# A change to a kernel

A Trainium2 kernel in raw Bass. Each change is traced through the code before it is run; then its result is given, and at the end why.

## The inputs

The reference program's inputs, by name, type and shape:

~~~text
L0_attn_x: float32 [16, 256, 128]
L0_attn_w_norm: float32 [128]
L0_attn_W_in: float32 [128, 384]
L0_attn_lambda_log: float32 [128]
L0_attn_W_out: float32 [128, 128]
L0_ffn_weight: float32 [128, 128]
L0_ffn_disha: float32 [64, 128]
L1_attn_time_mix_k: float32 [128]
L1_attn_time_mix_v: float32 [128]
L1_attn_time_mix_r: float32 [128]
L1_attn_time_decay: float32 [128]
L1_attn_time_first: float32 [128]
L1_attn_Wk: float32 [128, 128]
L1_attn_Wv: float32 [128, 128]
L1_attn_Wr: float32 [128, 128]
L1_attn_Wo: float32 [128, 128]
L1_attn_ln_w: float32 [128]
L1_attn_ln_b: float32 [128]
L1_ffn_ln1_w: float32 [128]
L1_ffn_ln1_b: float32 [128]
L1_ffn_ln2_w: float32 [128]
L1_ffn_ln2_b: float32 [128]
L1_ffn_conv_w: float32 [128, 1, 3]
L1_ffn_attn_w: float32 [128, 384]
L1_ffn_proj_w: float32 [128, 128]
L1_ffn_router_w: float32 [128, 4]
L1_ffn_expert_wv: float32 [4, 128, 1024]
L1_ffn_expert_proj: float32 [4, 512, 128]
~~~

## The kernel

This version passes the check below. Parts that the changes do not touch are left out, as marked.

~~~python
from contextlib import ExitStack
import concourse.bass as bass
from concourse import mybir
# ... lines 4 to 9 stand in the diff
ds = bass.ds
P = 128
B, T, C = 16, 256, 128
TOK = B * T
NT = TOK // P
CH = 512
NCH = TOK // CH
TPC = CH // P
SPC = CH // T
# ... lines 19 to 24 stand in the diff
K_PART = (0, 1, 2, 0, 1, 0)
MAX_ROW = 96
LANES = 4
PARAMS = ["w_norm", "lambda_log", "mix_k", "mix_v", "mix_r", "decay", "first", "ln_w", "ln_b",
          "ln1_w", "ln1_b", "ln2_w", "ln2_b", "conv0", "conv1", "conv2"]
GROUPS = ((0, 0, 4), (0, 4, 4), (1, 0, 8), (0, 8, 4), (0, 12, 4), (1, 8, 8))
NG = len(GROUPS)
NS = 12
class Signal:
    def __init__(self, sem, per=1):
        self.sem, self.per = sem, per
    def start(self, eng):
        eng.sem_inc(self.sem, 2 * self.per)
    def done(self, c, n=None):
        return (c + 2) * self.per + (self.per if n is None else n)
    def freed(self, c):
        return (c + 1) * self.per
class Fixed:
    def __init__(self, sem):
        self.sem = sem
class Lanes:
    def __init__(self, sems, per):
        self.sems, self.per = sems, per
    def start(self, eng):
        for s in self.sems:
            eng.sem_inc(s, self.per)
    def wait_done(self, eng, u, turn):
        eng.wait_ge(self.sems[u], (turn + 2) * self.per)
    def wait_freed(self, eng, u, turn):
        eng.wait_ge(self.sems[u], (turn + 1) * self.per)
def run_steps(eng, n, step, lag, period=2):
    lo = (lag + period - 1) // period * period
    hi = lo + (n - lo) // period * period
    def fixed(s):
        step(s, lambda l: (s - l, (s - l) % period, (s - l) // period), lambda l: 0 <= s - l < n)
    for s in range(lo):
        fixed(s)
    if hi > lo:
        with eng.Fori(0, (hi - lo) // period) as i:
            for w in range(lo, lo + period):
                step(i * period + w,
                     lambda l: (i * period + (w - l), (w - l) % period, i + (w - l) // period),
# ... lines 67 to 75 stand in the diff
                part(c, c % 2, c // 2)
def in_turn(eng, n, parts, period=2):
    def step(s, at, live):
        for lag, part in parts:
            if live(lag):
# ... lines 81 to 90 stand in the diff
        def sem(name):
            return ctx.enter_context(nc.semaphore(name))
        def signal(name, per=1):
            return Signal(sem(name), per)
        X = sb("X", [P, NT, C])
        XRES = sb("XRES", [P, NT, C])
        Y = sb("Y", [P, NT, C])
        V = sb("V", [P, NT, C])
        XA = V
        bn = sb("bn", [P, NT, 6])
        mean, var, half = (sb(k, [P, NT]) for k in ("mean", "var", "half"))
# ... lines 102 to 113 left out
        W_proj = sb("W_proj", [P, C])
        W_router = sb("W_router", [P, E])
        ident = sb("ident", [P, P])
        ident_b = sb("ident_b", [P, P], BF16)
        rope = sb("rope", [P, 2, T])
        masks = sb("masks", [P, 2, P])
        masks_b = sb("masks_b", [P, 2, 4, P], BF16)
        pick = sb("pick", [P, E])
# ... lines 122 to 125 left out
        ones = sb("ones", [P, T])
        xs = sb("xs", [P, 2, TPC, C])
        xT = sb("xT", [P, 2, CH])
        ta, tr, gv, ga, rv, uu, y = (sb(k, [P, 2, CH]) for k in ("ta", "tr", "gv", "ga", "rv", "uu", "y"))
# ... lines 130 to 132 left out
        hc = ga
        rot = mix
        full, rem = rv, uu
        kq = Y[:].rearrange("p n c -> p (n c)").bitcast(BF16)[:, 0:2 * 2 * 3 * CH].rearrange(
# ... lines 137 to 144 stand in the diff
        Pt = mix[:].rearrange("p u n t -> p (u n t)")[:, 0:2048].rearrange("p (u n) -> p u n", u=2)
        M = sb("M", [P, 2, 2, H])
        mp = hp[:].rearrange("p u s t -> p (u s t)").bitcast(BF16)[0:H, 0:LANES * 2 * T].rearrange(
# ... lines 148 to 163 stand in the diff
        prep_act = sem("prep_act")
        prep_pool = sem("prep_pool")
        N_POOL = 7
        stat_v = sem("stat_v")
        s_xs = signal("s_xs")
        s_new = signal("s_new")
        s_res = signal("s_res")
        s_tr = signal("s_tr")
        s_xT = signal("s_xT")
        s_out = signal("s_out")
        s_mmA = signal("s_mmA", 3)
        s_actA = signal("s_actA", 5)
# ... lines 176 to 180 left out
        s_mmC = signal("s_mmC", 3)
        s_sig = signal("s_sig")
        s_kvC = signal("s_kvC", 4)
        s_conv = signal("s_conv", 3)
        s_mmD = signal("s_mmD", 5)
        s_rot = signal("s_rot", 4)
        s_full = signal("s_full", 2)
        s_hi = signal("s_hi", 4)
        s_lo = signal("s_lo", 4)
        s_v = signal("s_v")
        s_st = Lanes([sem(f"s_st{u}") for u in range(2)], 32)
        s_ldst = Lanes([sem(f"s_ldst{u}") for u in range(LANES)], 16 * 12)
        s_mrow = Lanes([sem(f"s_mrow{u}") for u in range(LANES)], 32)
        s_use = signal("s_use")
        s_S = signal("s_S", NS)
        s_max = signal("s_max", NS)
        s_mT = signal("s_mT")
        s_mp = signal("s_mp", 2)
        s_ST = signal("s_ST", NG)
        s_exp = signal("s_exp", NG)
        s_pv = signal("s_pv", NG)
        s_yr = signal("s_yr", 2)
        s_yT = signal("s_yT", 2)
# ... lines 204 to 225 stand in the diff
            for s in (s_st, s_ldst, s_mrow):
                s.start(sp)
            for c in range(NCH):
                sp.dma_start(X[:, c * TPC:(c + 1) * TPC, :], x_tiles[:, c * TPC:(c + 1) * TPC, :])\
                  .then_inc(ld_x[c], 16)
            def store_parts(c, u, turn):
                for n in range(2):
# ... lines 233 to 238 stand in the diff
                           max(s_ST.per * (b - LANES + 3), 1))
                for n, (dst, split) in enumerate(((QS, Q_PART), (KS, K_PART))):
                    for k, part in enumerate(split):
                        sp.dma_start(
                            dst[D * k:D * (k + 1), u, :, :],
                            qk_dram[n, part, :, ds(b * T, T)].rearrange("(h d) t -> d h t", d=D),
                        ).then_inc(s_ldst.sems[u], 16)
            def max_rows(b, u, turn):
                sp.wait_ge(s_mp.sem, s_mp.done(b))
                for r in range(2):
                    sp.dma_start(QS[MAX_ROW + r:MAX_ROW + r + 1, u, :, :], mp[:, u, r, :])\
                      .then_inc(s_mrow.sems[u], 16)
# ... lines 251 to 264 stand in the diff
            for s in (s_rv, s_dif, s_vx, s_full, s_sum):
                s.start(pool)
            fills = ((ones[:], 1.0), (hp[:], 0.0), (stack_q[:], 0.0), (stack_k[:], 0.0), (Vx[:], 0.0),
                     (KS[MAX_ROW:MAX_ROW + 2, :, :, :], 1.0), (Vx[:, :, :, :, D:D + 1], 1.0))
            for n, (to, value) in enumerate(fills):
                if n:
                    pool.wait_ge(prep_pool, n)
                pool.memset(to, value).then_inc(prep_pool, 1)
            def gates(c, u, turn):
                pool.wait_ge(s_actA.sem, s_actA.done(c, 5))
                pool.wait_ge(s_uu.sem, s_uu.freed(c))
                pool.tensor_tensor(rv[:, u, :], tr[:, u, :], gv[:, u, :], ALU.mult).then_inc(s_rv.sem, 1)
            def shift(c, u, turn):
                pool.wait_ge(s_xT.sem, s_xT.done(TR0["C"] + c))
# ... lines 279 to 288 left out
            def spread_values(b, u, turn):
                pool.wait_ge(s_pv.sem, s_pv.freed(b))
                for kb in range(2):
                    ins = pool.tensor_copy(
                        Vx[:, u % 2, kb, :, 0:D],
                        V[:, ds(b * 2 + kb, 1), :].rearrange("p o (h d) -> p (o h) d", h=H))
                ins.then_inc(s_vx.sem, 1)
            pool.wait_ge(s_v.sem, s_v.done(NCH - 1))
            in_turn(pool, B, [(0, spread_values)])
            def add_streams(c, u, turn):
# ... lines 299 to 314 stand in the diff
            nc.scalar.activation(lam[:, 0:1], par("lambda_log"), ACT.Tanh, scale=0.5).then_inc(prep_act, 1)
            nc.scalar.activation(dec[:, 0:1], par("decay"), ACT.Tanh, scale=0.5).then_inc(prep_act, 1)
            def copy_turned(stage, users):
                def part(c, u, turn):
                    act.wait_ge(s_tr.sem, s_tr.done(TR0[stage] + c))
                    for sig, value in users:
                        act.wait_ge(sig.sem, value(c))
                    nc.scalar.copy(xT[:, u, :], ps[:, 0, :]).then_inc(s_xT.sem, 1)
                return part
            def scale_turned(stage, dst, w, b, users):
                def part(c, u, turn):
                    act.wait_ge(s_tr.sem, s_tr.done(TR0[stage] + c))
                    for sig, value in users:
                        act.wait_ge(sig.sem, value(c))
                    src, to = ps[:, 0, :], dst[:, u]
                    if dst is hp:
                        src, to = src.rearrange("p (s t) -> p s t", s=SPC), hp[:, u, :, 2:T + 2]
                    nc.scalar.activation(to, src, ACT.Identity, bias=par(b), scale=par(w)).then_inc(s_xT.sem, 1)
                return part
# ... lines 334 to 364 left out
            def attend(s, at, live):
# ... lines 366 to 368 left out
                for g in range(NG):
                    act.wait_ge(s_ST.sem, s_ST.done(b, g + 1))
                    act.wait_ge(s_pv.sem, s_pv.done(b, g - 1))
                    nc.scalar.activation(Pt[:, g % 2, :].rearrange("p (k n) -> p k n", k=2),
                                         ps[:, 2 + 2 * (g % 2):4 + 2 * (g % 2), :], ACT.Exp,
                                         scale=SCALE).then_inc(s_exp.sem, 1)
                    if g in (3, 5):
                        half = 0 if g == 3 else 1
                        act.wait_ge(s_pv.sem, s_pv.done(b, 3 * half + 3))
                        act.wait_ge(s_yT.sem, s_yT.done(b, half - 1))
# ... lines 379 to 399 stand in the diff
            def take_stats(src, c):
                for j in range(TPC):
                    dve.bn_stats(bn[:, tiles(c, j), :].rearrange("p o s -> p (o s)"),
                                 src[:, tiles(c, j), :].rearrange("p o c -> p (o c)"))
            links = [0]
            def link(*made):
                links[0] += 1
                made[-1].then_inc(stat_v, 1)
                dve.wait_ge(stat_v, links[0])
            def factors(stage, part):
# ... lines 410 to 431 left out
                    link(dve.scalar_tensor_tensor(out=r, in0=w, scalar=1.5, in1=r, op0=ALU.add, op1=ALU.mult))
                if stage in "AC":
                    link(dve.tensor_scalar(rp1[:, t], r1[:, t], 1.0, None, ALU.add),
                         dve.tensor_tensor(mr[:, t], mean[:, t], r1[:, t], ALU.mult))
# ... lines 436 to 445 stand in the diff
                        return
                    for j in range(TPC):
                        x = source[stage][:, tiles(c, j), :].rearrange("p o c -> p (o c)")
                        to = XRES[:, tiles(c, j), :].rearrange("p o c -> p (o c)")
                        if stage == "D":
                            ins = dve.tensor_scalar(to, x, mean[:, tiles(c, j)], r1[:, tiles(c, j)],
                                                    ALU.subtract, ALU.mult)
                        else:
                            ins = dve.tensor_scalar(to, x, rp1[:, tiles(c, j)], mr[:, tiles(c, j)],
                                                    ALU.mult, ALU.subtract)
                    ins.then_inc(s_res.sem, 1)
                return part
            def add_product(stage):
                k0 = NEW0[stage]
                to = XA if stage == "F" else X
                def part(c, u, turn):
                    dve.wait_ge(s_out.sem, s_out.done(k0 + c))
                    kept = X if stage == "B" else XRES
                    if stage != "B":
                        dve.wait_ge(s_res.sem, s_res.done(RES0[stage] + c))
                    dve.tensor_tensor(to[:, ds(c * TPC, TPC), :], ps[:, 7, :].rearrange("p (t c) -> p t c", t=TPC),
# ... lines 467 to 474 stand in the diff
                take_stats(X, c)
                if (c + 1) % (NCH // 2) == 0:
                    factors("A", c // (NCH // 2))
            dve.wait_ge(ld_w, 16 * N_W)
            dve.wait_ge(prep_act, 3)
            dve.wait_ge(prep_pool, 1)
            dve.tensor_scalar(W_in[:], W_in[:], par("w_norm"), None, ALU.mult).then_inc(prep, 1)
            dve.tensor_scalar(lam[:, 1:2], lam[:, 0:1], -0.5, -0.5, ALU.mult, ALU.add).then_inc(prep, 1)
            dve.tensor_scalar(dec[:, 1:2], dec[:, 0:1], 0.5, 0.5, ALU.mult, ALU.add).then_inc(prep, 1)
            dve.wait_ge(prep, 3)
            dve.tensor_scalar(W_out[:], W_out[:], lam[:, 1:2], None, ALU.mult).then_inc(prep, 1)
# ... lines 486 to 494 left out
                dve.wait_ge(s_out.sem, s_out.freed(NEW0["A"] + c))
# ... lines 496 to 521 left out
                dve.wait_ge(s_out.sem, s_out.freed(NEW0["C"] + c))
                dve.tensor_tensor(y[:, u, :], sk[:, u, :], rg[:, u, :], ALU.mult).then_inc(s_kvC.sem, 1)
            def convolve(c, u, turn):
                dve.wait_ge(s_xT.sem, s_xT.done(TR0["D"] + c))
# ... lines 526 to 541 left out
            def low_parts(c, u, turn):
                s_st.wait_freed(dve, u, turn)
                for n in range(2):
                    dve.wait_ge(s_hi.sem, s_hi.done(c, 2 * n + 1))
                    dve.tensor_tensor(rem[:, n, :], full[:, n, :], kq[:, u, n, 0, :], ALU.subtract)\
                        .then_inc(s_lo.sem, 1)
                    dve.wait_ge(s_hi.sem, s_hi.done(c, 2 * n + 2))
                    dve.tensor_tensor(kq[:, u, n, 2, :], rem[:, n, :], kq[:, u, n, 1, :], ALU.subtract)\
                        .then_inc(s_lo.sem, 1)
            dense([("A", 0, scale_inputs("A")), ("A", 2, recur), ("A", 3, add_product("A")),
                   ("B", 0, scale_inputs("B")), ("B", 1, add_product("B")),
                   ("C", 0, scale_inputs("C")), ("C", 1, mixes), ("C", 2, states), ("C", 3, add_product("C")),
                   ("D", 0, scale_inputs("D")), ("D", 1, convolve), ("D", 2, rotations), ("D", 2, low_parts)])
# ... lines 555 to 560 stand in the diff
                    dve.wait_ge(s_mT.sem, s_mT.freed(b))
                if n < 4:
                    to, src = M[:, u, 0, 4 * n:4 * n + 4], ps[:, n % 2, :].rearrange("p (h k) -> p h k", h=4)
                else:
                    h = 2 * (n - 4)
                    to, src = M[:, u, 1, h:h + 2], ps[:, n % 2, :].rearrange("p (h k) -> p h k", h=2)
                dve.tensor_reduce(to, src, AX_X, ALU.max).then_inc(s_max.sem, 1)
            def normalise(b, half):
                u = half
                dve.wait_ge(s_yT.sem, s_yT.done(b, half + 1))
# ... lines 571 to 580 left out
            def minus_max(b, u, turn):
# ... lines 582 to 585 left out
                dve.scalar_tensor_tensor(out=mp[:, u, 1, :], in0=ps[0:H, 7, 0:T], scalar=-1.0,
                                         in1=mp[:, u, 0, :], op0=ALU.mult, op1=ALU.subtract)\
                    .then_inc(s_mp.sem, 1)
            def attend(s, at, live):
                for n in range(NS):
                    if live(0):
                        b, u, _ = at(0)
                        maximum(b, u % 2, n)
                    if n == 2 and live(2):
                        normalise(at(2)[0], 1)
                if live(1):
                    normalise(at(1)[0], 0)
# ... lines 598 to 658 stand in the diff
                k0 = NEW0[stage]
                def part(c, u, turn_):
                    ready(c)
                    pe.wait_ge(s_new.sem, s_new.done(k0 + c - 1))
                    for j in range(TPC):
                        ins = pe.matmul(ps[:, 7, j * C:(j + 1) * C], a[:, u, j * P:(j + 1) * P], w[:],
                                        start=(j == 0), stop=True, skip_group_check=True)
                    ins.then_inc(s_out.sem, 1)
                return part
            pe.wait_ge(ld_w, 16 * N_W)
            pe.wait_ge(prep, 7)
            def project_a(c, u, turn_):
                pe.wait_ge(s_xT.sem, s_xT.done(TR0["A"] + c))
# ... lines 672 to 682 left out
            def project_d(c, u, turn_):
# ... lines 684 to 692 left out
                ins.then_inc(s_mmD.sem, 1)
            def weights_there(c, u, turn_):
                if c == 0:
                    pe.wait_ge(ld_w2, 16 * N_W2)
            dense([("A", 0, turn("A")), ("A", 1, project_a),
                   ("A", 3, product("A", y, W_out, lambda c: pe.wait_ge(s_y.sem, s_y.done(c)))),
                   ("B", 0, turn("B")),
                   ("B", 1, product("B", xT, W_ffn, lambda c: pe.wait_ge(s_xT.sem, s_xT.done(TR0["B"] + c)))),
# ... lines 701 to 707 stand in the diff
                if n < 4:
                    pe.matmul(bank, ident_b[:], masks_b[:, 0].rearrange("p k c -> p (k c)"), start=True, stop=False,
                              skip_group_check=True)
                    for k in range(4):
                        ins = pe.matmul(bank[:, k * P:(k + 1) * P], QS[0:MAX_ROW, lane, 4 * n + k, 0:P],
                                        KS[0:MAX_ROW, lane, 4 * n + k, 0:P], start=False, stop=True,
                                        skip_group_check=True)
# ... lines 715 to 759 left out
            def attend(s, at, live):
# ... lines 761 to 765 left out
                for g in range(NG):
# ... lines 767 to 773 left out
                    if live(1):
# ... lines 775 to 779 left out
                        if g == 4:
                            pe.wait_ge(s_mp.sem, s_mp.done(b1))
                            turn_outputs(b1, 0)
                    if g == 4 and live(0):
                        b0, lane0, _ = at(0)
                        pe.wait_ge(s_max.sem, s_max.done(b0))
                        if live(1):
                            pe.wait_ge(s_yn.sem, s_yn.done(b1, 1))
                        for q in range(2):
                            ins = pe.transpose(ps[0:H, 7, q * P:(q + 1) * P], M[:, lane0 % 2, q, :], ident[:])
                        ins.then_inc(s_mT.sem, 1)
# ... lines 791 to 830 stand in the diff
    import concourse.bacc as bacc
    from concourse.bass_utils import run_bass_kernel_spmd as run
    g = {k: np.asarray(v) for k, v in inputs.items()}
    L1 = "L1_attn_"
    F = "L1_ffn_"
# ... lines 836 to 841 left out
    freq = (1.0 / np.float32(10000.0) ** (np.arange(0, D, 2, dtype=np.float32) / np.float32(D))).astype(np.float32)
    angle = np.arange(T, dtype=np.float32)[:, None] * freq[None, :]
    angle = np.concatenate([angle, angle], 1).T
# ... lines 845 to 850 stand in the diff
        "params": np.stack(columns, 1),
        "w_in": g["L0_attn_W_in"], "w_out": g["L0_attn_W_out"], "w_ffn": g["L0_ffn_weight"].T,
# ... lines 853 to 862 stand in the diff
    for name, a in arrays.items():
        a = np.ascontiguousarray(a)
        data[f"in_{name}"] = a
# ... lines 866 to 870 left out
~~~

## The check

Each version is built for the chip and then run in the instruction-level simulator with its race detector on. The run must end, and the outputs must be finite and agree with the reference within bounds. A version can fail by a data race, a semaphore race, a deadlock, NaN or inf, wrong values, a read of memory that it has not written, or a refusal by the build. The simulator fills memory that was never written with NaN and refuses most reads of bytes that still belong to an earlier tile. The race detector takes semaphore waits and drains, with what follows from them, as order. Queue order serves between TensorE's matmuls and transposes, except in the row-tile case below; on another engine it does not order a compute instruction's write after an earlier compute instruction's read, whatever the distance. It also counts as data races, when nothing orders them, two engines on one PSUM bank and 32-partition quadrant, reads included; two matmuls from different row tiles of one tiling mode into one bank and quadrant; and two Pool instructions in which different Q7 cores both read or both write the same 16 partitions, the cores being counted from each operand's start partition. A wait on an engine's compute instruction covers its earlier compute instructions. Most reads of SBUF or PSUM bytes last written under another tensor's name are refused, padding included.

## Change 1, to the kernel above

~~~diff
--- before.py
+++ after.py
@@ -4,6 +4,7 @@
 F32 = mybir.dt.float32
 BF16 = mybir.dt.bfloat16
 I32 = mybir.dt.int32
+U32 = mybir.dt.uint32
 ALU = mybir.AluOpType
 ACT = mybir.ActivationFunctionType
 AX_X = mybir.AxisListType.X
@@ -19,6 +20,10 @@
 H, D = 16, 8
 E, FF = 4, 512
 FB = FF // P
+GROUPS_G = 2
+GT = NT // GROUPS_G
+GB = GT + E - 1
+NB = GROUPS_G * GB
 LN_EPS, RMS_EPS = 1e-5, 1e-6
 SCALE = float(D) ** -0.5
 Q_PART = (0, 0, 0, 1, 1, 2)
@@ -67,9 +72,9 @@
                      lambda l: True)
     for s in range(hi, n + lag):
         fixed(s)
-START = {"A": 0, "B": NCH + 2, "C": 2 * NCH + 2, "D": 3 * NCH + 4}
+START = {"A": 0, "B": NCH + 2, "C": 2 * NCH + 2, "D": 3 * NCH + 4, "F": 0, "G": NCH // GROUPS_G + 1}
 def dense(parts):
-    for s in range(START["D"] + NCH + 2):
+    for s in range(START["D"] + NCH + 3):
         for stage, lag, part in parts:
             c = s - START[stage] - lag
             if 0 <= c < NCH:
@@ -81,10 +86,12 @@
                 part(*at(lag))
     run_steps(eng, n, step, max(lag for lag, _ in parts), period)
 def model_kernel(nc, x_in, params_in, w_in, w_out, w_ffn, disha2, w_kvr, w_o, w_qk, w_v, w_proj,
-                 w_router, w_up, w_down, ident_in, rope_in, mask_in, pick_in, out):
+                 w_router, w_up, w_down, ident_in, rope_in, mask_in, pick_in, before_in, block_in, out):
     x_tiles = x_in.rearrange("(n p) c -> p n c", p=P)
     out_tiles = out.rearrange("(n p) c -> p n c", p=P)
     qk_dram = nc.dram_tensor("qk_parts", [2, 3, P, TOK], BF16, kind="Internal").ap()
+    sorted_in = nc.dram_tensor("sorted_in", [NB * P, C], F32, kind="Internal").ap()
+    sorted_out = nc.dram_tensor("sorted_out", [NB * P, C], F32, kind="Internal").ap()
     with ExitStack() as ctx:
         def sb(name, shape, dt=F32):
             return ctx.enter_context(nc.sbuf_tensor(name, shape, dt))
@@ -137,8 +144,8 @@
             "p (u n a t) -> p u n a t", u=2, n=2, a=3)
         stack_q = sb("stack_q", [P, LANES * H * T // 2])
         QS = stack_q[:].bitcast(BF16).rearrange("p (l h t) -> p l h t", l=LANES, h=H)
-        W_up = stack_q[:, 0:E * 2 * FF].rearrange("p (e f) -> p e f", e=E)
-        W_down = stack_q[:, E * 2 * FF:E * 3 * FF].rearrange("p (e f c) -> p e f c", e=E, f=FB)
+        W_up = stack_q[:, 0:E * 2 * FF]
+        W_down = stack_q[:, E * 2 * FF:E * 3 * FF]
         stack_k = sb("stack_k", [P, LANES * H * T // 2])
         KS = stack_k[:].bitcast(BF16).rearrange("p (l h t) -> p l h t", l=LANES, h=H)
         Vx = sb("Vx", [P, 2, 2, H, 32])
@@ -148,16 +155,41 @@
             "h (l r t) -> h l r t", l=LANES, r=2)
         yr = xs[:].rearrange("p u t c -> p u (t c)")
         rden = sb("rden", [P, 2, 2, 2, 4])
-        lmax, smax = (sb(k, [P, TPC]) for k in ("lmax", "smax"))
-        eq, pk, oh = (sb(k, [P, TPC, E]) for k in ("eq", "pk", "oh"))
-        sg, glu = ta, tr
+        HN = Y
+        used = [0]
+        def late(*shape):
+            n = 1
+            for k in shape:
+                n *= k
+            a = stack_k[:, used[0]:used[0] + n]
+            used[0] += n
+            if len(shape) == 1:
+                return a
+            names = "abc"[:len(shape)]
+            return a.rearrange(f"p ({' '.join(names)}) -> p {' '.join(names)}",
+                               **{k: v for k, v in zip(names, shape)})
+        hs = late(LANES, C)
+        hT, yo = late(2, C), late(2, C)
+        xTg, sg, glu, gT = ta, tr, gv, ga
+        before = sb("before", [P, P])
+        before_b, ones_b = (sb(k, [P, P], BF16) for k in ("before_b", "ones_b"))
+        block_at = sb("block_at", [P, NB])
+        logits, pk, oh, at4 = (late(NT, E) for _ in range(4))
+        oh_b = late(NT * E // 2).bitcast(BF16).rearrange("p (t e) -> p t e", e=E)
+        lmax, smax, posf = (late(NT) for _ in range(3))
+        pos = late(NT).bitcast(U32)
+        cum = late(E, GT)
+        padded_i = late(E).bitcast(I32)
+        padded, ends, starts = (late(E) for _ in range(3))
+        expf = late(NB)
+        exp_i = late(NB).bitcast(I32)
         ps = ctx.enter_context(nc.psum_tensor("ps", [P, 8, 512], F32))
         def par(name):
             k = PARAMS.index(name)
             return params[:, k:k + 1]
         ld_x = [sem(f"ld_x{c}") for c in range(NCH)]
         ld_w = sem("ld_w")
-        N_W, N_W2 = 6, 9
+        N_W, N_W2 = 6, 11
         ld_w2 = sem("ld_w2")
         ld_e = sem("ld_e")
         prep = sem("prep")
@@ -204,22 +236,27 @@
         s_rden = signal("s_rden", 2)
         s_yn = signal("s_yn", 2)
         s_vx = signal("s_vx")
-        s_yc = signal("s_yc")
         s_sum = signal("s_sum")
-        s_rt = signal("s_rt")
-        s_oh = signal("s_oh", 5)
-        s_up = signal("s_up", 2 * E * FB)
-        s_silu = signal("s_silu", E * FB)
-        s_glu = signal("s_glu", E * FB)
-        s_dn = signal("s_dn", E * FB)
-        s_acc = signal("s_acc", E)
+        zeroed = sem("zeroed")
+        s_turnG, s_xTG, s_rt, s_lg = (signal(k) for k in ("s_turnG", "s_xTG", "s_rt", "s_lg"))
+        s_cnt = sem("s_cnt")
+        route_v = sem("route_v")
+        scattered = [sem(f"scattered{g}") for g in range(GROUPS_G)]
+        gathered = [sem(f"gathered{c}") for c in range(NCH)]
+        s_hs = Lanes([sem(f"s_hs{u}") for u in range(LANES)], 16)
+        s_yo = Lanes([sem(f"s_yo{u}") for u in range(2)], 16)
+        s_bT, s_hT, s_up, s_silu, s_glu, s_gT, s_gTc, s_dn, s_yc = (
+            signal(k) for k in ("s_bT", "s_hT", "s_up", "s_silu", "s_glu", "s_gT", "s_gTc", "s_dn", "s_yc"))
+        s_fin = sem("s_fin")
         stored = sem("stored")
         XS0 = {k: NCH * n for n, k in enumerate("ABCDG")}
-        TR0 = {k: NCH * n for n, k in enumerate("ABCDFG")}
+        TR0 = {k: NCH * n for n, k in enumerate("ABCDF")}
         RES0 = {k: NCH * n for n, k in enumerate("ACF")}
         NEW0 = {k: NCH * n for n, k in enumerate("ABCF")}
         TWICE = "ACD"
         source = {"A": X, "B": X, "C": X, "D": X, "G": XA}
+        ONE_HOT = [6 + g * (17 + E) for g in range(GROUPS_G)]
+        ROUTED = [17 + g * (17 + E) for g in range(GROUPS_G)]
         block = ctx.enter_context(nc.Block())
         @block.sync
         def _(sp):
@@ -233,6 +270,8 @@
                     sp.wait_ge(s_lo.sem, s_lo.done(c, 2 * n + 2))
                     sp.dma_start(qk_dram[n, :, :, ds(c * CH, CH)].rearrange("a p t -> p a t"),
                                  kq[:, u, n, :, :]).then_inc(s_st.sems[u], 16)
+            sp.wait_ge(prep_pool, 4)
+            sp.dma_start(sorted_in.rearrange("(p n) c -> p (n c)", p=P), stack_q[:, 0:NB * C]).then_inc(zeroed, 16)
             dense([("D", 2, store_parts)])
             def load_stack(b, u, turn):
                 sp.wait_ge(s_ST.sem, s_ST.per * (b - LANES + 3) if not isinstance(b, int) else
@@ -251,14 +290,29 @@
             for u in range(2):
                 s_st.wait_done(sp, u, NCH // 2 - 1)
             sp.wait_ge(prep_pool, N_POOL)
+            sp.wait_ge(zeroed, 16)
             in_turn(sp, B, [(0, load_stack), (2, max_rows)], LANES)
             sp.wait_ge(s_ST.sem, s_ST.done(B - 1))
             sp.dma_start(W_up, w_up).then_inc(ld_e, 16)
             sp.dma_start(W_down, w_down).then_inc(ld_e, 16)
-            def store_out(c, u, turn):
-                sp.wait_ge(s_acc.sem, s_acc.done(c))
-                sp.dma_start(out_tiles[:, ds(c * TPC, TPC), :], XRES[:, ds(c * TPC, TPC), :]).then_inc(stored, 16)
-            in_turn(sp, NCH, [(0, store_out)])
+            def load_block(k, u, turn):
+                sp.wait_ge(s_bT.sem, s_bT.done(k - LANES) if not isinstance(k, int) else max(k - LANES + 3, 1))
+                sp.dma_start(hs[:, u, :], sorted_in[ds(k * P, P), :]).then_inc(s_hs.sems[u], 16)
+            def store_block(k, u, turn):
+                sp.wait_ge(s_yc.sem, s_yc.done(k))
+                sp.dma_start(sorted_out[ds(k * P, P), :], yo[:, u % 2, :]).then_inc(s_yo.sems[u % 2], 16)
+            def blocks(s, at, live):
+                if live(0):
+                    load_block(*at(0))
+                if live(3):
+                    store_block(*at(3))
+            for g in range(GROUPS_G):
+                sp.wait_ge(scattered[g], 16 * GT)
+            run_steps(sp, NB, blocks, 3, LANES)
+            for c in range(NCH):
+                sp.wait_ge(s_fin, c + 1)
+                sp.dma_start(out_tiles[:, c * TPC:(c + 1) * TPC, :], XRES[:, c * TPC:(c + 1) * TPC, :])\
+                  .then_inc(stored, 16)
             sp.wait_ge(stored, 16 * NCH)
         @block.gpsimd
         def _(pool):
@@ -299,16 +353,34 @@
                 pool.wait_ge(s_new.sem, s_new.done(NEW0["F"] + c))
                 pool.tensor_tensor(XRES[:, ds(c * TPC, TPC), :], X[:, ds(c * TPC, TPC), :],
                                    XA[:, ds(c * TPC, TPC), :], ALU.add).then_inc(s_sum.sem, 1)
-            in_turn(pool, NCH, [(0, add_streams)])
+            dense([("F", 1, add_streams)])
+            for g in range(GROUPS_G):
+                if g == 0:
+                    pool.wait_ge(zeroed, 16)
+                pool.wait_ge(route_v, ROUTED[g])
+                for t in range(g * GT, (g + 1) * GT):
+                    pool.indirect_dma_start(
+                        out=sorted_in, out_offset=bass.IndirectOffsetOnAxis(ap=pos[:, t:t + 1], axis=0),
+                        in_=HN[:, t, :], in_offset=None).then_inc(scattered[g], 16)
+            for g in range(GROUPS_G):
+                for u in range(2):
+                    k = (g + 1) * GB
+                    pool.wait_ge(s_yo.sems[u], 16 * (1 + (k + 1 - u) // 2))
+                for t in range(g * GT, (g + 1) * GT):
+                    pool.indirect_dma_start(
+                        out=X[:, t, :], out_offset=None, in_=sorted_out,
+                        in_offset=bass.IndirectOffsetOnAxis(ap=pos[:, t:t + 1], axis=0))\
+                        .then_inc(gathered[t // TPC], 16)
         @block.scalar
         def _(act):
-            for s in (s_xT, s_actA, s_sig, s_hi, s_v, s_exp, s_yr, s_yc, s_silu):
+            for s in (s_xT, s_actA, s_sig, s_hi, s_v, s_exp, s_yr, s_xTG, s_lg, s_hT, s_silu, s_gTc):
                 s.start(act)
             for n, (dst, src) in enumerate((
                     (params[:], params_in), (W_in[:], w_in), (ident[:], ident_in), (W_out[:], w_out),
                     (W_ffn[:], w_ffn), (DISHA[:], disha2), (W_kvr[:], w_kvr), (W_o[:], w_o),
                     (W_qk[:], w_qk), (W_v[:], w_v), (W_proj[:], w_proj), (W_router[:], w_router),
-                    (rope[:], rope_in), (masks[:], mask_in), (pick[:], pick_in))):
+                    (rope[:], rope_in), (masks[:], mask_in), (pick[:], pick_in),
+                    (before[:], before_in), (block_at[:], block_in))):
                 act.dma_start(dst, src).then_inc(ld_w if n < N_W else ld_w2, 16)
             act.wait_ge(ld_w, 16 * N_W)
             nc.scalar.activation(first[:], par("first"), ACT.Exp).then_inc(prep_act, 1)
@@ -379,21 +451,34 @@
                         nc.scalar.copy(yr[:, half, :], ps[:, 6, :]).then_inc(s_yr.sem, 1)
             run_steps(act, B, attend, 1)
             out_f = lambda c: s_out.freed(NEW0["F"] + c)
-            def take_outputs(c, u, turn):
-                act.wait_ge(s_tr.sem, s_tr.freed(TR0["F"] + c))
-                nc.scalar.copy(xs[:, u], Y[:, ds(c * TPC, TPC), :]).then_inc(s_yc.sem, 1)
-            act.wait_ge(s_yn.sem, s_yn.done(B - 1))
-            in_turn(act, NCH, [(0, take_outputs), (1, copy_turned("F", [(s_out, out_f)]))])
-            def act_g(c, u, turn):
-                for n in range(E * FB):
-                    act.wait_ge(s_up.sem, s_up.done(c, 2 * n + 1))
-                    act.wait_ge(s_glu.sem, s_glu.done(c, n - 1))
-                    nc.scalar.activation(sg[:, n % 2, :], ps[:, 2 + n % 2, :], ACT.Silu).then_inc(s_silu.sem, 1)
-            in_turn(act, NCH, [(0, scale_turned("G", xT, "ln2_w", "ln2_b", [(s_up, s_up.freed)])), (1, act_g)])
+            def scale_g(c, u, turn):
+                act.wait_ge(s_turnG.sem, s_turnG.done(c))
+                act.wait_ge(s_rt.sem, s_rt.freed(c))
+                nc.scalar.activation(xTg[:, u, :], ps[:, 1, :], ACT.Identity, bias=par("ln2_b"),
+                                     scale=par("ln2_w")).then_inc(s_xTG.sem, 1)
+            def take_logits(c, u, turn):
+                act.wait_ge(s_rt.sem, s_rt.done(c))
+                nc.scalar.copy(logits[:, c * TPC:(c + 1) * TPC, :],
+                               ps[:, 2 + u, 0:TPC * E].rearrange("p (t e) -> p t e", t=TPC)).then_inc(s_lg.sem, 1)
+            dense([("F", 0, copy_turned("F", [(s_out, out_f)])), ("G", 0, scale_g), ("G", 1, take_logits)])
+            def block_in_(k, u, turn):
+                act.wait_ge(s_bT.sem, s_bT.done(k))
+                act.wait_ge(s_up.sem, s_up.freed(k))
+                nc.scalar.activation(hT[:, u, :], ps[:, 0, 0:P], ACT.Identity, bias=par("ln2_b"),
+                                     scale=par("ln2_w")).then_inc(s_hT.sem, 1)
+            def block_silu(k, u, turn):
+                act.wait_ge(s_up.sem, s_up.done(k))
+                act.wait_ge(s_glu.sem, s_glu.freed(k))
+                nc.scalar.activation(sg[:, u, :], ps[:, 1 + u, :], ACT.Silu).then_inc(s_silu.sem, 1)
+            def block_turned(k, u, turn):
+                act.wait_ge(s_gT.sem, s_gT.done(k))
+                act.wait_ge(s_dn.sem, s_dn.freed(k))
+                nc.scalar.copy(gT[:, u, :], ps[:, 5, :]).then_inc(s_gTc.sem, 1)
+            in_turn(act, NB, [(2, block_turned), (0, block_in_), (1, block_silu)])
         @block.vector
         def _(dve):
             for s in (s_xs, s_new, s_res, s_uu, s_y, s_mix, s_kvC, s_conv, s_rot, s_lo, s_max,
-                      s_mp, s_rden, s_yn, s_oh, s_glu, s_acc):
+                      s_mp, s_rden, s_yn, s_glu, s_yc):
                 s.start(dve)
             def tiles(c, j):
                 return ds(c * TPC + j, 1)
@@ -436,10 +521,12 @@
             def scale_inputs(stage):
                 f = rs if stage in TWICE else r1
                 def part(c, u, turn):
-                    dve.wait_ge(s_tr.sem, s_tr.freed(TR0[stage] + c))
+                    if stage != "G":
+                        dve.wait_ge(s_tr.sem, s_tr.freed(TR0[stage] + c))
                     for j in range(TPC):
                         x = source[stage][:, tiles(c, j), :].rearrange("p o c -> p (o c)")
-                        ins = dve.tensor_scalar(xs[:, u, j, :], x, mean[:, tiles(c, j)],
+                        to = HN[:, c * TPC + j, :] if stage == "G" else xs[:, u, j, :]
+                        ins = dve.tensor_scalar(to, x, mean[:, tiles(c, j)],
                                                 f[:, tiles(c, j)], ALU.subtract, ALU.mult)
                     ins.then_inc(s_xs.sem, 1)
                     if stage in "BG":
@@ -467,8 +554,8 @@
                                       kept[:, ds(c * TPC, TPC), :], ALU.add).then_inc(s_new.sem, 1)
                     dve.drain()
                     take_stats(to, c)
-                    if stage != "F" and (c + 1) % (NCH // 2) == 0:
-                        factors("ABCD"["ABCD".index(stage) + 1], c // (NCH // 2))
+                    if (c + 1) % (NCH // 2) == 0:
+                        factors({"A": "B", "B": "C", "C": "D", "F": "G"}[stage], c // (NCH // 2))
                 return part
             for c in range(NCH):
                 dve.wait_ge(ld_x[c], 16)
@@ -555,6 +642,8 @@
             dve.wait_ge(ld_w2, 16 * N_W2)
             for k in range(4):
                 dve.tensor_copy(masks_b[:, :, k, :], masks[:]).then_inc(prep, 1)
+            dve.tensor_copy(before_b[:], before[:]).then_inc(prep, 1)
+            dve.tensor_copy(ones_b[:], ones[:, 0:P]).then_inc(prep, 1)
             def maximum(b, u, n):
                 dve.wait_ge(s_S.sem, s_S.done(b, n + 1))
                 if n == 0:
@@ -598,61 +687,82 @@
                 if live(0):
                     minus_max(*at(0))
             run_steps(dve, B, attend, 2, LANES)
-            in_turn(dve, NCH, [(0, add_product("F"))])
-            def choose(c, u, turn):
-                dve.wait_ge(s_rt.sem, s_rt.done(c))
-                dve.wait_ge(s_acc.sem, s_acc.done(c - 1))
-                lg = ps[:, 1, 0:TPC * E].rearrange("p (t e) -> p t e", t=TPC)
-                dve.tensor_reduce(lmax[:], lg, AX_X, ALU.max).then_inc(s_oh.sem, 1)
-                dve.wait_ge(s_oh.sem, s_oh.done(c, 1))
-                wide = lambda a: a[:].rearrange("p (t e) -> p t e", e=1).to_broadcast([P, TPC, E])
-                dve.tensor_tensor(eq[:], lg, wide(lmax), ALU.is_equal).then_inc(s_oh.sem, 1)
-                dve.wait_ge(s_oh.sem, s_oh.done(c, 2))
-                dve.tensor_tensor(pk[:], eq[:], pick[:].rearrange("p (t e) -> p t e", t=1).to_broadcast([P, TPC, E]),
-                                  ALU.mult).then_inc(s_oh.sem, 1)
-                dve.wait_ge(s_oh.sem, s_oh.done(c, 3))
-                dve.tensor_reduce(smax[:], pk[:], AX_X, ALU.max).then_inc(s_oh.sem, 1)
-                dve.wait_ge(s_oh.sem, s_oh.done(c, 4))
-                dve.tensor_tensor(oh[:], pk[:], wide(smax), ALU.is_equal).then_inc(s_oh.sem, 1)
-                dve.wait_ge(s_oh.sem, s_oh.done(c, 5))
-            def gate(c, n):
-                dve.wait_ge(s_silu.sem, s_silu.done(c, n + 1))
-                dve.wait_ge(s_up.sem, s_up.done(c, 2 * n + 2))
-                dve.wait_ge(s_dn.sem, s_dn.done(c, n - 1))
-                dve.tensor_tensor(glu[:, n % 2, :], sg[:, n % 2, :], ps[:, 4 + n % 2, :], ALU.mult)\
-                    .then_inc(s_glu.sem, 1)
-            def accumulate(c, e):
-                dve.wait_ge(s_dn.sem, s_dn.done(c, FB * (e + 1)))
-                dve.wait_ge(s_acc.sem, s_acc.done(c, e))
-                for j in range(TPC):
-                    to = XRES[:, tiles(c, j), :].rearrange("p o c -> p (o c)")
-                    ins = dve.scalar_tensor_tensor(out=to, in0=ps[:, 6 + e % 2, j * C:(j + 1) * C],
-                                                   scalar=oh[:, j, e:e + 1], in1=to, op0=ALU.mult, op1=ALU.add)
-                ins.then_inc(s_acc.sem, 1)
-            def experts(c, u, turn):
-                choose(c, u, turn)
-                for n in range(E * FB):
-                    gate(c, n)
-                    if n % FB == 1 and n > FB:
-                        accumulate(c, n // FB - 1)
-                accumulate(c, E - 1)
-            for part in range(2):
-                factors("G", part)
-            dve.wait_ge(s_sum.sem, s_sum.done(NCH - 1))
-            in_turn(dve, NCH, [(0, scale_inputs("G")), (1, experts)])
+            def route(c, u, turn):
+                if (c + 1) % (NCH // GROUPS_G):
+                    return
+                g = c // (NCH // GROUPS_G)
+                t = slice(g * GT, (g + 1) * GT)
+                k = slice(g * GB, (g + 1) * GB)
+                wide = lambda a: a.rearrange("p (t e) -> p t e", e=1).to_broadcast([P, GT, E])
+                over = lambda a: a.rearrange("p (t e) -> p t e", t=1).to_broadcast([P, GT, E])
+                def link(*made):
+                    routes[0] += 1
+                    made[-1].then_inc(route_v, 1)
+                    dve.wait_ge(route_v, routes[0])
+                dve.wait_ge(s_lg.sem, s_lg.done(c))
+                link(dve.tensor_reduce(lmax[:, t], logits[:, t, :], AX_X, ALU.max))
+                link(dve.tensor_tensor(pk[:, t, :], logits[:, t, :], wide(lmax[:, t]), ALU.is_equal))
+                link(dve.tensor_tensor(pk[:, t, :], pk[:, t, :], over(pick[:]), ALU.mult))
+                link(dve.tensor_reduce(smax[:, t], pk[:, t, :], AX_X, ALU.max))
+                link(dve.tensor_tensor(oh[:, t, :], pk[:, t, :], wide(smax[:, t]), ALU.is_equal))
+                link(dve.tensor_copy(oh_b[:, t, :], oh[:, t, :]))
+                assert routes[0] == ONE_HOT[g]
+                dve.wait_ge(s_cnt, g + 1)
+                tile_n = ps[:, 5, 0:GT * E].rearrange("p (t e) -> p t e", t=GT)
+                link(*(dve.tensor_tensor_scan(cum[:, e, :], ones[:, 0:GT], tile_n[:, :, e], 0.0, ALU.mult, ALU.add)
+                       for e in range(E)))
+                link(dve.tensor_scalar(padded_i, cum[:, :, GT - 1], float(P - 1), None, ALU.add))
+                shift = P.bit_length() - 1
+                link(dve.tensor_scalar(padded_i, padded_i, shift, shift, ALU.logical_shift_right,
+                                       ALU.logical_shift_left))
+                link(dve.tensor_copy(padded, padded_i))
+                link(dve.tensor_tensor_scan(ends, ones[:, 0:E], padded, float(g * GB * P), ALU.mult, ALU.add))
+                link(dve.tensor_tensor(starts, ends, padded, ALU.subtract),
+                     dve.tensor_tensor(at4[:, t, :], cum[:].rearrange("p e t -> p t e"), tile_n, ALU.subtract))
+                link(dve.tensor_tensor(at4[:, t, :], at4[:, t, :],
+                                       ps[:, 4, 0:GT * E].rearrange("p (t e) -> p t e", t=GT), ALU.add))
+                link(dve.tensor_tensor(at4[:, t, :], at4[:, t, :], over(starts), ALU.add))
+                link(dve.tensor_tensor(at4[:, t, :], at4[:, t, :], oh[:, t, :], ALU.mult))
+                link(dve.tensor_reduce(posf[:, t], at4[:, t, :], AX_X, ALU.add))
+                link(dve.tensor_copy(pos[:, t], posf[:, t]))
+                assert routes[0] == ROUTED[g]
+                link(dve.tensor_scalar(expf[:, k], block_at[:, k], starts[:, 1:2], None, ALU.is_ge))
+                for e in range(2, E):
+                    link(dve.scalar_tensor_tensor(out=expf[:, k], in0=block_at[:, k], scalar=starts[:, e:e + 1],
+                                                  in1=expf[:, k], op0=ALU.is_ge, op1=ALU.add))
+                link(dve.tensor_scalar(exp_i[:, k], expf[:, k], float(FF), None, ALU.mult))
+            routes = [0]
+            dense([("F", 1, add_product("F")), ("G", 0, scale_inputs("G")), ("G", 2, route)])
+            def block_glu(k, u, turn):
+                dve.wait_ge(s_silu.sem, s_silu.done(k))
+                dve.wait_ge(s_gT.sem, s_gT.freed(k))
+                dve.tensor_tensor(glu[:, u, :], sg[:, u, :], ps[:, 3 + u, :], ALU.mult).then_inc(s_glu.sem, 1)
+            def block_out(k, u, turn):
+                dve.wait_ge(s_dn.sem, s_dn.done(k))
+                s_yo.wait_freed(dve, u, turn)
+                dve.tensor_copy(yo[:, u, :], ps[:, 6 + u, 0:C]).then_inc(s_yc.sem, 1)
+            in_turn(dve, NB, [(1, block_glu), (2, block_out)])
+            for c in range(NCH):
+                dve.wait_ge(gathered[c], 16 * TPC)
+                t = slice(c * TPC, (c + 1) * TPC)
+                if c == 0:
+                    dve.wait_ge(s_sum.sem, s_sum.done(NCH - 1))
+                dve.tensor_tensor(XRES[:, t, :], XRES[:, t, :], X[:, t, :], ALU.add).then_inc(s_fin, 1)
         @block.tensor
         def _(pe):
-            for s in (s_tr, s_out, s_mmA, s_mmC, s_mmD, s_S, s_mT, s_ST, s_pv, s_yT, s_rt, s_up, s_dn):
+            for s in (s_tr, s_out, s_mmA, s_mmC, s_mmD, s_S, s_mT, s_ST, s_pv, s_yT, s_turnG, s_rt, s_bT, s_up,
+                      s_gT, s_dn):
                 s.start(pe)
             def turn(stage):
                 def part(c, u, turn_):
                     pe.wait_ge(s_xT.sem, s_xT.done(TR0[stage] + c - 1))
                     if stage == "F":
-                        pe.wait_ge(s_yc.sem, s_yc.done(c))
+                        pe.wait_ge(s_yn.sem, s_yn.done(B - 1))
                     else:
                         pe.wait_ge(s_xs.sem, s_xs.done(XS0[stage] + c))
                     for j in range(TPC):
-                        ins = pe.transpose(ps[:, 0, j * P:(j + 1) * P], xs[:, u, j, :], ident[:])
+                        src = Y[:, c * TPC + j, :] if stage == "F" else xs[:, u, j, :]
+                        ins = pe.transpose(ps[:, 0, j * P:(j + 1) * P], src, ident[:])
                     ins.then_inc(s_tr.sem, 1)
                 return part
             def product(stage, a, w, ready):
@@ -701,7 +811,7 @@
                    ("C", 0, weights_there), ("C", 0, turn("C")), ("C", 1, project_c),
                    ("C", 3, product("C", y, W_o, lambda c: pe.wait_ge(s_kvC.sem, s_kvC.done(c)))),
                    ("D", 0, turn("D")), ("D", 1, project_d)])
-            pe.wait_ge(prep, 11)
+            pe.wait_ge(prep, 13)
             def scores(b, lane, n):
                 pe.wait_ge(s_max.sem, s_max.done(b, n - 1))
                 bank = ps[:, n % 2, :]
@@ -791,40 +901,68 @@
                 if live(1):
                     weigh(b1, lane1 % 2, NG - 1)
             run_steps(pe, B, attend, 2, LANES)
-            in_turn(pe, NCH, [(0, turn("F")), (1, product(
-                "F", xT, W_proj, lambda c: pe.wait_ge(s_xT.sem, s_xT.done(TR0["F"] + c))))])
-            def route(c, u):
-                pe.wait_ge(s_xT.sem, s_xT.done(TR0["G"] + c))
-                pe.wait_ge(s_oh.sem, s_oh.done(c - 1))
+            def turn_g(c, u, turn_):
+                pe.wait_ge(s_xTG.sem, s_xTG.done(c - 1))
+                pe.wait_ge(s_xs.sem, s_xs.done(XS0["G"] + c))
                 for j in range(TPC):
-                    ins = pe.matmul(ps[:, 1, j * E:(j + 1) * E], xT[:, u, j * P:(j + 1) * P], W_router[:],
+                    ins = pe.transpose(ps[:, 1, j * P:(j + 1) * P], HN[:, c * TPC + j, :], ident[:])
+                ins.then_inc(s_turnG.sem, 1)
+            def logits_g(c, u, turn_):
+                pe.wait_ge(s_xTG.sem, s_xTG.done(c))
+                pe.wait_ge(s_lg.sem, s_lg.freed(c))
+                for j in range(TPC):
+                    ins = pe.matmul(ps[:, 2 + u, j * E:(j + 1) * E], xTg[:, u, j * P:(j + 1) * P], W_router[:],
                                     start=(j == 0), stop=True, skip_group_check=True)
                 ins.then_inc(s_rt.sem, 1)
-            def up(c, u, n):
-                e, f = n // FB, n % FB
-                pe.wait_ge(s_glu.sem, s_glu.done(c, n - 1))
-                for k in range(2):
-                    pe.matmul(ps[:, 2 + 2 * k + n % 2, :], W_up[:, e, k * FF + f * P:k * FF + (f + 1) * P],
-                              xT[:, u, :], start=True, stop=True).then_inc(s_up.sem, 1)
-            def down(c, u, n):
-                e, f = n // FB, n % FB
-                pe.wait_ge(s_glu.sem, s_glu.done(c, n + 1))
-                if f == 0:
-                    pe.wait_ge(s_acc.sem, s_acc.done(c, e - 1))
-                for j in range(TPC):
-                    ins = pe.matmul(ps[:, 6 + e % 2, j * C:(j + 1) * C], glu[:, n % 2, j * P:(j + 1) * P],
-                                    W_down[:, e, f, :], start=(f == 0 and j == 0), stop=(f == FB - 1),
-                                    skip_group_check=True)
+            def count_g(c, u, turn_):
+                if (c + 1) % (NCH // GROUPS_G):
+                    return
+                g = c // (NCH // GROUPS_G)
+                pe.wait_ge(route_v, ONE_HOT[g])
+                o = oh_b[:, g * GT:(g + 1) * GT, :].rearrange("p t e -> p (t e)")
+                pe.matmul(ps[:, 4, 0:GT * E], before_b[:], o, start=True, stop=True)
+                pe.matmul(ps[:, 5, 0:GT * E], ones_b[:], o, start=True, stop=True).then_inc(s_cnt, 1)
+            dense([("F", 0, turn("F")),
+                   ("F", 1, product("F", xT, W_proj, lambda c: pe.wait_ge(s_xT.sem, s_xT.done(TR0["F"] + c)))),
+                   ("G", 0, turn_g), ("G", 1, logits_g), ("G", 2, count_g)])
+            pe.wait_ge(ld_e, 32)
+            pe.wait_ge(route_v, ROUTED[-1] + E)
+            def block_turn(k, u, turn_):
+                s_hs.wait_done(pe, u, turn_)
+                pe.wait_ge(s_hT.sem, s_hT.done(k - 1))
+                pe.transpose(ps[:, 0, 0:P], hs[:, u, :], ident[:]).then_inc(s_bT.sem, 1)
+            def block_up(k, u, turn_, e):
+                pe.wait_ge(s_hT.sem, s_hT.done(k))
+                pe.wait_ge(s_glu.sem, s_glu.freed(k))
+                for n in range(2):
+                    ins = pe.matmul(ps[:, 1 + 2 * n + u % 2, :], hT[:, u % 2, :], W_up[:, ds(e * 2 + n * FF, FF)],
+                                    start=True, stop=True)
+                ins.then_inc(s_up.sem, 1)
+            def block_back(k, u, turn_):
+                pe.wait_ge(s_glu.sem, s_glu.done(k))
+                pe.wait_ge(s_gTc.sem, s_gTc.done(k - 1))
+                for f in range(FB):
+                    ins = pe.transpose(ps[:, 5, f * P:(f + 1) * P], glu[:, u % 2, f * P:(f + 1) * P], ident[:])
+                ins.then_inc(s_gT.sem, 1)
+            def block_down(k, u, turn_, e):
+                pe.wait_ge(s_gTc.sem, s_gTc.done(k))
+                pe.wait_ge(s_yc.sem, s_yc.freed(k))
+                for f in range(FB):
+                    ins = pe.matmul(ps[:, 6 + u % 2, 0:C], gT[:, u % 2, f * P:(f + 1) * P],
+                                    W_down[:, ds(e + f * C, C)], start=(f == 0), stop=(f == FB - 1))
                 ins.then_inc(s_dn.sem, 1)
-            def experts(c, u, turn_):
-                route(c, u)
-                up(c, u, 0)
-                for n in range(1, E * FB):
-                    up(c, u, n)
-                    down(c, u, n - 1)
-                down(c, u, E * FB - 1)
-            pe.wait_ge(ld_e, 32)
-            in_turn(pe, NCH, [(0, turn("G")), (1, experts)])
+            def blocks(s, at, live):
+                def expert(l):
+                    return pe.value_load(exp_i[0:1, ds(at(l)[0], 1)], min_val=0, max_val=(E - 1) * FF)
+                if live(2):
+                    block_back(*at(2))
+                if live(0):
+                    block_turn(*at(0))
+                if live(1):
+                    block_up(*at(1), expert(1))
+                if live(2):
+                    block_down(*at(2), expert(2))
+            run_steps(pe, NB, blocks, 2, LANES)
 _OUTS = [((B, T, C), "float32")]
 def kernel(**inputs):
     import numpy as np
@@ -845,6 +983,7 @@
     sign = np.where(np.arange(D) < D // 2, -1.0, 1.0)[:, None]
     rope = np.stack([np.tile(np.cos(angle), (H, 1)), np.tile(np.sin(angle) * sign, (H, 1))], 1).astype(np.float32)
     q, k = np.arange(P)[:, None], np.arange(P)[None, :]
+    before = (q < k).astype(np.float32)
     mask = np.stack([np.where(k > q, -1e30, 0.0), np.where(q > k, -1e30, 0.0)], 1).astype(np.float32)
     arrays = {
         "x": g["L0_attn_x"].reshape(TOK, C),
@@ -853,10 +992,11 @@
         "disha2": np.concatenate([g["L0_ffn_disha"], g["L0_ffn_disha"]], 0),
         "w_kvr": np.concatenate([g[L1 + "Wk"].T, g[L1 + "Wv"].T, g[L1 + "Wr"].T], 1), "w_o": g[L1 + "Wo"].T,
         "w_qk": np.concatenate([wq, wq[:, turned], wk, wk[:, turned]], 1), "w_v": wv, "w_proj": g[F + "proj_w"],
-        "w_router": g[F + "router_w"], "w_up": g[F + "expert_wv"].transpose(1, 0, 2),
-        "w_down": g[F + "expert_proj"].reshape(E, FB, P, C).transpose(2, 0, 1, 3),
+        "w_router": g[F + "router_w"], "w_up": g[F + "expert_wv"].transpose(1, 0, 2).reshape(C, E * 2 * FF),
+        "w_down": g[F + "expert_proj"].reshape(E, FB, P, C).transpose(2, 0, 1, 3).reshape(P, E * FF),
         "ident": np.eye(P, dtype=np.float32), "rope": rope, "mask": mask,
         "pick": np.tile(np.arange(E, 0, -1, dtype=np.float32), (P, 1)),
+        "before": before, "block": np.tile(np.arange(NB, dtype=np.float32) * P, (P, 1)),
     }
     nc = bacc.Bacc("TRN2", target_bir_lowering=False, num_devices=1)
     data, args = {}, []
~~~

### Trace

1. The hunks, in order.
- `U32`; `GROUPS_G=2`, `GT=16`, `GB=19`, `NB=38`. `START` gains F=0 and G=5, and `dense` runs one step longer.
- DRAM tensors `sorted_in` and `sorted_out`, [4864,128] each. `W_up` and `W_down` become flat views of `stack_q`.
- `late(...)` carves `stack_k` into `hs`, `hT`, `yo`, `logits`, `pos`, `exp_i` and others. `HN = Y`. `N_W2 = 11`.
- Semaphores: `s_yc` moves, and `s_oh` and `s_acc` go. New are, among others, `zeroed`, `route_v`, `scattered`, `gathered`, `Lanes` `s_hs` (4) and `s_yo` (2), and the block signals.
- sync: a zero-fill DMA, block loads and stores, final stores. gpsimd: scatters and gathers. scalar, vector, tensor: the new F/G dense part and the block pipeline on banks 0 to 7; start lists edited. Host: `before`, `block`, flat weights.

2. Space in the aliases. `stack_k` holds 4*16*256/2 = 8192 words per partition. `late` takes 512+256+256 = 1024, then 4*128 = 512, 64, 96, 32, 64, 4, 12, 38, 38, which makes 1884. `W_up` and `W_down` end at word 6144 of 8192. The zero fill reads 38*128 = 4864 words of `stack_q`. All of them fit.

3. Is the zero fill ordered? `fills` sets `stack_q` as the third memset, and sync waits `prep_pool` >= 4. Before `load_stack` rewrites `QS` it waits `zeroed` 16, and Pool waits `zeroed` before it scatters. Read and write are both closed.

4. Does `HN` overwrite `Y` before `turn("F")` reads it? Vector writes chunk c of `HN` at step 5+c, after `add_product("F")` of chunk c+4 in the same step. That one waits `s_out` of product F c+4, which Tensor issues after transposes 0 to c+4. For c=4..7 every F product has been waited on. Ordered by `dve.wait_ge(s_out.sem, ...)`.

5. Dense F/G order at step 10. Tensor: turn_g 5, logits_g 4, count_g 3, which waits `route_v` 6. Vector: scale G 5, then route(3), which waits `s_lg.done(3)`, produced by Scalar at step 9. Vector gives six links, then waits `s_cnt` 1 from count_g. No cycle appears. The link count per group is 6, then scan 7, add 8, shift 9, copy 10, ends 11, starts/at4 12, four tensor steps to 16 with the reduce, pos 17; then 1+2+1 = 4. Thus 17 and 38 match `ROUTED`, and `ROUTED[-1] + E` = 42 is reached.

6. Banks there: F uses 0 and 7, G uses 1, 2, 3, counts use 4 and 5. The first F transpose waits `s_yn.done(B - 1)`, past the attention readers. Count 1 waits `route_v` 27, after group 0's reads of banks 4 and 5 (links up to 21). No bank clash is visible.

7. Routing arithmetic. The `before` matmul gives the count of q<m in a tile, `cum - tile_n` gives earlier tiles, and `starts` gives the padded base. The padded sum is at most floor((2048+4*127)/128) = 19 blocks = `GB`. Positions are unique, as the Trainium skill's DMA page asks of a scatter. Each expert offset is expert*512, so `e*2` is expert*1024 in `W_up` and `e` is expert*512 in `W_down`. Both are correct.

8. The block pipeline starts. Which start values do its waits assume? `Signal.done(c)` is c+3, so a `Signal` needs two start increments; `Lanes.wait_done` asks for (turn+2)*per, so a `Lanes` needs one `per` on each semaphore from `start`. Start lists after the change:
- scalar: `s_xTG, s_lg, s_hT, s_silu, s_gTc` are present.
- vector: `s_glu, s_yc` are present.
- tensor: `s_turnG, s_rt, s_bT, s_up, s_gT, s_dn` are present.
- gpsimd: `(s_rv, s_dif, s_vx, s_full, s_sum)`, not in any hunk.
- sync: `for s in (s_st, s_ldst, s_mrow): s.start(sp)`, which lies between the hunks ending at old line 225 and starting at 233, so it is unchanged.
`s_hs` and `s_yo` are in none of them. The left-out lines are untouched by the change and cannot name these new objects.

9. Does some other increment stand in? The only ones on `s_hs.sems` are in `load_block`, `.then_inc(s_hs.sems[u], 16)`, one per block. By hand: at k=0 sync waits `s_bT` >= max(0-4+3,1) = 1, and the start gave 2, so the load of block 0 is issued and lane 0 reaches 16. Tensor at `block_turn(0)` calls `s_hs.wait_done(pe, 0, 0)`, a wait for (0+2)*16 = 32. The value stays 16.

10. Can lane 0 get its second 16? That comes from `load_block(4)`. Sync must first pass step 3, where `store_block(0)` waits `s_yc.done(0)` = 3. `s_yc` starts at 2 and its third increment is Vector's `block_out(0)`, which needs `s_dn.done(0)`, from Tensor. Even past that, load 4 waits `s_bT.done(0)` = 3, the very transpose that is stuck. Tensor waits for lane 0, sync waits for Tensor, and neither moves. Scalar waits `s_bT.done(0)`, Vector `s_silu.done(0)`, Pool `s_yo` at 16*11.

11. Could `s_yo` show the same intent? Pool waits 16*(1 + (19+1-0)//2) = 176 for u=0, while blocks 0,2,..,18 give ten stores = 160. The leading 1 presumes the missing start as well; `s_yo.wait_freed` at turn 0 asks 16 and would also block Vector. Two places agree that a start was assumed.

12. Remaining places. The gathers write `X`, which `add_streams` reads on Pool. `s_sum` is waited only by Vector after `gathered[0]`, so this order is doubtful, but the gathers lie behind the stuck wait and are not reached. The scatters write disjoint rows after `zeroed`, and `scattered[g]` is waited in full at 256, the right use of a shared DMA semaphore. `value_load` reads `exp_i` after `route_v` 42. Scans with one SBUF and one PSUM input, and shifts on an int32 view, break no printed rule.

13. Weighing. The missing start of `s_hs` hangs every schedule at the first block: 32 is asked and 16 is the most that can come. The possible `X` race lies after it, and nothing before it was found unordered. A build refusal of some new operand is the small rest. The forecast is a hang in which Tensor and sync wait for each other.

Verdict before the run: it deadlocks (chance of passing: 3 in 100).

### Result

The version deadlocked.

~~~text
DeadlockException: Deadlock detected!
simulate(): machine quiescent with 5 timeline(s) still parked — deadlock:
  Core 0: DVE waits for ACT, ACT waits for PE, PE waits for SP, SP waits for DVE.
  The program has branches, so an instruction said to be still to come may never run.
  Core 0: DVE is stuck at I-3548 (EventSemaphore, just before kernel.py:739): s_silu (Sem188) is 2 and must be >= 3. ACT I-1449 (Activation, kernel.py:472) would add 1, but comes 6 instructions after I-1442, where ACT is stuck; 3 more instructions would add to it.
  Core 0: ACT is stuck at I-1442 (EventSemaphore, just before kernel.py:467): s_bT (Sem185) is 2 and must be >= 3. PE I-5949 (Matmult, kernel.py:933) would add 1, but comes 1 instruction after I-5948, where PE is stuck; 9 more instructions would add to it.
  Core 0: PE is stuck at I-5948 (EventSemaphore, just before kernel.py:933): s_hs0 (Sem179) is 16 and must be >= 32. SP I-408 (DMACopy, kernel.py:300) would add 16, but comes 5 instructions after I-389, where SP is stuck; 1 more instruction would add to it.
  Core 0: SP is stuck at I-389 (DMACopy, kernel.py:303): s_yc (Sem193) is 2 and must be >= 3. DVE I-3572 (TensorCopy, kernel.py:743) would add 1, but comes 9 instructions after I-3548, where DVE is stuck; 3 more instructions would add to it.
  Core 0: PL is stuck at I-790 (EventSemaphore, just before kernel.py:370): s_yo0 (Sem183) is 0 and must be >= 176. SP I-389 (DMACopy, kernel.py:303) would add 16, but SP is stuck at it; 4 more instructions would add to it.
~~~

## Trying a fix

Steps 8 and 9 found this: PE at I-5948 has s_hs0 at 16 and needs 32. Step 11 gives s_yo the same missing start. Sync, which raises both, should start them. Step 12's unordered X gather is mended too, by a Pool wait on s_sum.

~~~diff
--- before.py
+++ after.py
@@ -261,5 +261,5 @@
         @block.sync
         def _(sp):
-            for s in (s_st, s_ldst, s_mrow):
+            for s in (s_st, s_ldst, s_mrow, s_hs, s_yo):
                 s.start(sp)
             for c in range(NCH):
@@ -363,4 +363,5 @@
                         out=sorted_in, out_offset=bass.IndirectOffsetOnAxis(ap=pos[:, t:t + 1], axis=0),
                         in_=HN[:, t, :], in_offset=None).then_inc(scattered[g], 16)
+            pool.wait_ge(s_sum.sem, s_sum.done(NCH - 1))
             for g in range(GROUPS_G):
                 for u in range(2):
~~~

Lane 0 reaches 32 with the first load, and ten even stores bring s_yo0 to the 176 that Pool asks. The s_sum wait asks for 10, two from the start and eight from add_streams, so it can be met. The block pipeline runs for the first time: the dynamic weight slices and the group 0 gathers beside group 1 stores are the remaining risk, if the detector takes an indirect read as the whole tensor. Chance of passing: 72 in 100.

The patched version passed the check.

The run confirms that the block pipeline now ends with right values and no race reported; the patched version was not run on a chip. The start-list line cures the hang and gives up nothing. The `s_sum` wait was not tested alone, so the run does not prove that it was needed. It holds back only the gathers on Pool. The forecast's feared refusal of group 0 gathers beside group 1 stores did not occur.

## Why change 1 failed

The deciding rule is the code's own offset in `Lanes`: `wait_done` asks for `(turn + 2) * self.per`, so it counts on one `per` from `start`. In the earlier kernel the class was safe because all three of its `Lanes` were in sync's start loop.

The values and the order on each engine are in the program, so a chip would hang too (not run); the Trainium skill's page "Debugging Trainium Hangs" lists unsatisfiable semaphore waits as a cause.

The trace in hindsight. Steps 8 to 10 decided it.

One number is wrong: step 6 says "group 0's reads of banks 4 and 5 (links up to 21)". The last such read is link 13 (`ps[:, 4, ...]` added into `at4`); link 21 ends the whole group. The conclusion holds, as count 1 waits for 27.

Step 13's "Tensor and sync wait for each other" shortens a cycle of four engines; step 10 had named Vector's `block_out(0)` in between.

Step 11's 160 is a count from the code, as `s_yo0` still stood at 0 in the failing run. Step 12's doubt over `X` is not settled by either run: the first stopped before the gathers, and the patched version already has `pool.wait_ge(s_sum.sem, s_sum.done(NCH - 1))` before them.

To carry over. When a change adds semaphores of a helper whose waits carry a start offset, check that each new object is in some engine's start list, and compute the first wait against what the first trip can supply.
